# A change to a kernel

A Trainium2 kernel in raw Bass. Each change is traced through the code before it is run; then its result is given, and at the end why.

## The inputs

From the reference program:

~~~python
kernel_name = 'mk_recurrent_d1_jaxref_r8_d65e1a'
~~~

The reference program's inputs, by name, type and shape:

~~~text
L0_attn_x: float32 [4, 512, 128]
L0_attn_Wq: float32 [128, 4096]
L0_attn_Wk: float32 [128, 4096]
L0_attn_Wv: float32 [128, 4096]
L0_attn_Wo: float32 [4096, 128]
L0_attn_bo: float32 [128]
L0_ffn_wqkv: float32 [2, 128, 1536]
L0_ffn_q_scale: float32 [2, 64]
L0_ffn_k_scale: float32 [2, 64]
L0_ffn_wo: float32 [2, 512, 128]
L0_ffn_ln_g: float32 [2, 128]
L0_ffn_ln_b: float32 [2, 128]
L0_ffn_w1: float32 [2, 128, 682]
L0_ffn_b1: float32 [2, 682]
L0_ffn_w2: float32 [2, 341, 128]
L0_ffn_b2: float32 [2, 128]
~~~

## The kernel

This version passes the check below. Parts that the changes do not touch are left out, as marked.

~~~python
import concourse.bass as bass
# ... lines 2 to 11 stand in the diff
LH, LD = 64, 64
LSCALE = LD ** -0.5
LEPS = 1e-6
DEPTH, FH, FD, WIN = 2, 8, 64, 64
INNER = FH * FD
HID = int(DIM * 4 * 2 / 3)
QK_SCALE = 8.0
# ... lines 19 to 21 left out
RSQRT_GUESS = 0x5F3759DF + 1
CT = 64
CHUNKS = TOKENS // (2 * CT)
HALF = P // 2
# ... lines 26 to 31 stand in the diff
def nth(i, per_turn, k=0):
    return i * per_turn + k + 1
def wait_alone(engine, semaphore, value):
    engine.wait_ge(semaphore, value)
    engine.nop(nofuse=True)
RSQRT_STEPS = 11
def rsqrt(nc, dve, y, x, work, stepped, before):
    steps = [lambda: nc.vector.tensor_scalar(work.bitcast(I32), x.bitcast(I32), 1, -1,
                                             ALU.logical_shift_right, ALU.bitwise_xor),
             lambda: nc.vector.tensor_scalar(y.bitcast(I32), work.bitcast(I32), RSQRT_GUESS, None, ALU.add)]
    for _ in range(3):
        steps += [lambda: nc.vector.scalar_tensor_tensor(out=work, in0=y, scalar=-0.5, in1=y,
                                                         op0=ALU.mult, op1=ALU.mult),
                  lambda: nc.vector.tensor_tensor(work, work, x, ALU.mult),
                  lambda: nc.vector.scalar_tensor_tensor(out=y, in0=work, scalar=1.5, in1=y,
                                                         op0=ALU.add, op1=ALU.mult)]
    for k, step in enumerate(steps):
        step().then_inc(stepped, 1)
        dve.wait_ge(stepped, before + k + 1)
# ... lines 51 to 78 stand in the diff
            return ctx.enter_context(nc.sbuf_tensor(name, shape, FP32))
        def sem(name):
            return ctx.enter_context(nc.semaphore(name))
        xc = sb("xc", [P, CHUNKS, DIM])
        xsq = sb("xsq", [P, CHUNKS, DIM])
        stat = sb("stat", [P, 4, CHUNKS])
        x_in = sem("x_in")
# ... lines 86 to 92 stand in the diff
        @block.sync
        def _(sp):
            for h in range(2):
                sp.dma_start(x_tok[h * HALF:(h + 1) * HALF, :, :], x_by_chunk[h]).then_inc(x_in, 16)
        @block.gpsimd
        def _(pool):
            nc.gpsimd.memset(ident[:, :], 0.0).then_inc(ident_zero, 1)
            pool.wait_ge(ident_zero, 1)
            nc.gpsimd.affine_select(out=ident[:, :], in_=ident[:, :], compare_op=ALU.not_equal, fill=1.0,
                                    base=0, pattern=[[-1, P]], channel_multiplier=1).then_inc(ident_ready, 1)
        @block.vector
        def _(dve):
            dve.wait_ge(x_in, 32)
            nc.vector.reduce_sum(stat[:, 0, :], x_tok[:, :, :], AX_X).then_inc(stat_step, 1)
            dve.wait_ge(stat_step, 1)
            nc.vector.tensor_scalar(stat[:, 1, :], stat[:, 0, :], 1.0 / DIM, None, ALU.mult).then_inc(stat_step, 1)
            dve.wait_ge(stat_step, 2)
            nc.vector.tensor_tensor(xc[:, :, :], x_tok[:, :, :], per_token(1), ALU.subtract).then_inc(centred, 1)
            dve.wait_ge(squared, 1)
            nc.vector.reduce_sum(stat[:, 2, :], xsq[:, :, :], AX_X).then_inc(stat_step, 1)
            dve.wait_ge(stat_step, 3)
            nc.vector.tensor_scalar(stat[:, 3, :], stat[:, 2, :], 1.0 / DIM, LN_EPS, ALU.mult, ALU.add) \
                .then_inc(stat_step, 1)
# ... lines 116 to 133 stand in the diff
            pe.wait_ge(xn_ready, 1)
            for c in range(CHUNKS):
                turn = nc.tensor.transpose(psum[:, c // 4, (c % 4) * P:(c % 4 + 1) * P], xc[:, c, :], ident[:, :])
                if c % 4 == 3:
                    turn.then_inc(turned, 1)
def gate_branch(nc, keep, wqkv, q_scale, k_scale, fwo, ln_g, ln_b, w1, b1, w2, b2, rot, lin_w):
    res, gate, ident, psum = (keep[n] for n in ("res", "gate", "ident", "psum"))
    with ExitStack() as ctx:
        def sb(name, shape):
            return ctx.enter_context(nc.sbuf_tensor(name, shape, FP32))
        def sem(name):
            return ctx.enter_context(nc.semaphore(name))
        wqkv_sb = sb("wqkv_sb", [P, 3 * INNER])
        fwo_sb = sb("fwo_sb", [P, INNER // P, DIM])
        w1_sb = sb("w1_sb", [P, 2 * HID])
        w2_sb = sb("w2_sb", [P, len(HID_TILES), DIM])
        qk_gain = sb("qk_gain", [P, 2, FD])
        lng_sb, lnb_sb, b2_sb = sb("lng_sb", [P, 1]), sb("lnb_sb", [P, 1]), sb("b2_sb", [P, 1])
# ... lines 152 to 157 stand in the diff
        v_tok = sb("v_tok", [P, QT, INNER])
        k_t = sb("k_t", [P, FH // 2, WIN + SEQ])
        o_t = sb("o_t", [P, FH // 2, SEQ])
        qk_sq = sb("qk_sq", [P, 2 * FH, FD])
# ... lines 162 to 169 left out
        s_stat = sb("s_stat", [P, 4, FH])
        p_own = sb("p_own", [P, FH, P])
        p_prev = sb("p_prev", [P, FH, P])
# ... lines 173 to 186 stand in the diff
        qkn_ready, cos_ready, sin_ready, rot_ready = (sem("qkn_ready"), sem("cos_ready"),
                                                      sem("sin_ready"), sem("rot_ready"))
        qk_turned, qkt_ready = sem("qk_turned"), sem("qkt_ready")
        sim_ready, masked_ready, max_ready, negmax_ready = (sem("sim_ready"), sem("masked_ready"),
                                                            sem("max_ready"), sem("negmax_ready"))
        exp_ready, rsum_ready, prob_ready = sem("exp_ready"), sem("rsum_ready"), sem("prob_ready")
# ... lines 193 to 195 left out
        hsq_ready, var_ready, rstd_ready, hn_ready = (sem("hsq_ready"), sem("var_ready"),
# ... lines 197 to 203 left out
        block = ctx.enter_context(nc.Block())
        NF = len(HID_TILES)
        LAYER_DMAS = 2 + 1 + NF + 2 + 3 + 2 * NF
        G_BANK = [6, 0, 1]
        A_BANK = [3, 4, 5]
        @block.sync
        def _(sp):
            sp.dma_start(rot_sb[:, :, :, :, :].rearrange("p a b t d -> p (a b t d)"), rot).then_inc(tab_in, 16)
            with sp.Fori(0, DEPTH) as layer:
                sp.wait_ge(unit_done, nth(layer, BATCH, BATCH - 1))
                def load(dst, src):
                    sp.dma_start(dst, src).then_inc(w_in, 16)
                load(wqkv_sb[:, :], wqkv[layer])
                for n, scale in enumerate((q_scale, k_scale)):
                    load(qk_gain[:, n, :], scale[layer].partition_broadcast(P))
                load(fwo_sb[:, :, :], fwo[layer].rearrange("(c p) n -> p c n", p=P))
                load(w1_sb[:, :], w1[layer])
                for f, (f0, m) in enumerate(HID_TILES):
                    load(w2_sb[0:m, f, :], w2[layer][f0:f0 + m, :])
                    for part in range(2):
                        load(b1_sb[0:m, part, f:f + 1],
# ... lines 225 to 232 stand in the diff
            nc.gpsimd.memset(k_t[:, :, 0:WIN], 0.0).then_inc(consts, 1)
            nc.gpsimd.memset(prob[:, :, 0:WIN], 0.0).then_inc(consts, 1)
            nc.gpsimd.memset(mask[:, :, :], 0.0).then_inc(consts, 1)
            pool.wait_ge(consts, 4)
            nc.gpsimd.affine_select(out=mask[:, :, :], in_=mask[:, :, :], compare_op=ALU.is_ge, fill=MASKED,
                                    base=0, pattern=[[0, 2], [1, KEYS]], channel_multiplier=-1).then_inc(consts, 1)
            pool.wait_ge(consts, 5)
            nc.gpsimd.affine_select(out=mask[:, :, :], in_=mask[:, :, :], compare_op=ALU.is_ge, fill=MASKED,
                                    base=WIN, pattern=[[0, 2], [-1, KEYS]], channel_multiplier=1).then_inc(consts, 1)
            pool.wait_ge(consts, 6)
            nc.gpsimd.memset(mask[:, 0, 0:WIN], MASKED).then_inc(consts, 1)
            with pool.Fori(0, UNITS) as u:
                for t in range(QT):
                    def rotate(t):
                        pool.wait_ge(qkn_ready, nth(u, QT, t))
                        for half in range(2):
                            to = slice(half * 32, half * 32 + 32)
                            of = slice(32 - half * 32, 64 - half * 32)
                            table = rot_gain[:, 1, :, t, to].unsqueeze(2).broadcast_to([P, 2, FH, 32])
                            part = nc.gpsimd.tensor_tensor(
                                qk_sin[:, :, to].rearrange("p (a h) d -> p a h d", a=2),
                                qk_n[:, :, of].rearrange("p (a h) d -> p a h d", a=2), table, ALU.mult)
                        part.then_inc(sin_ready, 1)
                    if t == 0:
                        rotate(0)
                    if t + 1 < QT:
                        rotate(t + 1)
                    pool.wait_ge(rsum_ready, nth(u, QT, t))
# ... lines 261 to 266 stand in the diff
            def square_and_values(u, t):
                act.wait_ge(qkv_ready, nth(u, QT, t))
                nc.scalar.activation(qk_sq[:, :, :].rearrange("p h d -> p (h d)"),
                                     psum[:, 0:2, :].rearrange("p a n -> p (a n)"), ACT.Square).then_inc(sq_ready, 1)
                nc.scalar.activation(v_tok[:, t, :], psum[:, 2, :], ACT.Copy).then_inc(v_ready, 1)
# ... lines 272 to 276 left out
            with act.Fori(0, DEPTH) as layer:
                wait_alone(act, w_in, nth(layer, LAYER_DMAS * 16, LAYER_DMAS * 16 - 1))
                with act.Fori(0, BATCH) as b:
# ... lines 280 to 282 left out
                    for t in range(QT):
# ... lines 284 to 286 left out
                        for s in range(FH):
                            e = nc.scalar.activation(prob[:, s, WIN:], s_mask[:, s, :], ACT.Exp,
                                                     bias=s_stat[:, 1, s:s + 1], scale=QK_SCALE,
# ... lines 290 to 294 left out
                        nc.scalar.activation(p_own[:, :, :].rearrange("p h n -> p (h n)"),
                                             psum[:, 3:5, :].rearrange("p a n -> p (a n)"), ACT.Copy) \
                            .then_inc(pown_ready, 1)
                    act.wait_ge(hc_ready, nth(u, 1))
                    nc.scalar.activation(hsq[:, :], hc[:, :], ACT.Square).then_inc(hsq_ready, 1)
# ... lines 300 to 310 stand in the diff
            chunks = v_tok[:, :, :].rearrange("p b t -> p (b t)").rearrange("p (c h s) -> p c h s", h=2, s=CT)
            nc.scalar.activation(chunks, by_chunk, ACT.Silu).then_inc(silu_ready, 1)
            for g in range(CHUNKS // 4):
                act.wait_ge(gate_turned, g + 1)
                nc.scalar.activation(gate[:, 4 * g:4 * g + 4, :].rearrange("p c n -> p (c n)"), psum[:, g, :],
                                     ACT.Copy).then_inc(gate_ready, 1)
        @block.vector
        def _(dve):
# ... lines 319 to 346 left out
            with dve.Fori(0, DEPTH) as layer:
# ... lines 348 to 358 left out
                with dve.Fori(0, BATCH) as b:
# ... lines 360 to 397 left out
                    nc.vector.scalar_tensor_tensor(out=std[:, :], in0=rstd[:, :], scalar=-0.5, in1=rstd[:, :],
                                                   op0=ALU.mult, op1=ALU.mult).then_inc(refine, 1)
                    dve.wait_ge(refine, nth(u, 3, 1))
                    nc.vector.tensor_tensor(std[:, :], std[:, :], var[:, :], ALU.mult).then_inc(refine, 1)
                    dve.wait_ge(refine, nth(u, 3, 2))
# ... lines 403 to 418 stand in the diff
            def project(u, t):
                if t:
                    pe.wait_ge(v_ready, nth(u, QT, t - 1))
                    pe.wait_ge(qkt_ready, nth(u, QT, t - 1))
                for n in range(3):
                    last = nc.tensor.matmul(psum[:, n, :], h_t[:, t * P:(t + 1) * P],
                                            wqkv_sb[:, n * INNER:(n + 1) * INNER], start=True, stop=True)
                last.then_inc(qkv_ready, 1)
            def turn_qk(u, t):
                pe.wait_ge(rot_ready, nth(u, QT, t))
                for n in range(2):
                    for pair in range(FH // 2):
                        pairs = qk_rot[:, n * FH + 2 * pair:n * FH + 2 * pair + 2, :]
                        last = nc.tensor.transpose(psum[:, n, pair * P:(pair + 1) * P],
                                                   pairs.rearrange("p h d -> p (h d)"), ident[:, :])
                last.then_inc(qk_turned, 1)
            with pe.Fori(0, DEPTH) as layer:
                wait_alone(pe, w_in, nth(layer, LAYER_DMAS * 16, LAYER_DMAS * 16 - 1))
                with pe.Fori(0, BATCH) as b:
# ... lines 438 to 475 left out
                    for pair in range(FH // 2):
                        last = nc.tensor.matmul(psum[:, 2, :], fwo_sb[:, pair, :], o_t[:, pair, :],
# ... lines 478 to 489 left out
                    for f, (f0, m) in enumerate(HID_TILES):
                        pe.wait_ge(ffn_ready, nth(u, NF, f))
                        last = nc.tensor.matmul(psum[:, 2, :], w2_sb[0:m, f, :], ffn[0:m, f, :],
                                                start=(f == 0), stop=(f == NF - 1))
                    last.then_inc(w2_ready, 1)
            pe.wait_ge(silu_ready, 1)
            chunks = v_tok[:, :, :].rearrange("p b (c n) -> p (b c) n", n=P)
            for c in range(CHUNKS):
# ... lines 498 to 539 stand in the diff
        block = ctx.enter_context(nc.Block())
# ... lines 541 to 546 stand in the diff
            for jb in range(2):
                for ib in range(2):
                    p0 = jb * HALF + ib * 32
                    sp.dma_start(wo_sb[p0:p0 + 32, :, :], rows[jb, ib]).then_inc(wo_in, 16)
            sp.dma_start(bo_sb[:, :], bo.partition_broadcast(P)).then_inc(wo_in, 16)
            out_by_chunk = out.rearrange("b t d -> (b t) d").rearrange("(h c s) d -> h c s d", h=2, s=CT)
# ... lines 553 to 574 stand in the diff
                pool.wait_ge(y_chain, nth(c, 2))
# ... lines 576 to 607 stand in the diff
                        nc.vector.tensor_scalar(k_acc[:, :, :], slot("k", g), 0.0, None, ALU.max).then_inc(read["k"], 1)
                    else:
                        dve.wait_ge(read["k"], nth(c, NG, g - 1))
                        nc.vector.scalar_tensor_tensor(out=k_acc[:, :, :], in0=slot("k", g), scalar=0.0,
                                                       in1=k_acc[:, :, :], op0=ALU.max, op1=ALU.add) \
                            .then_inc(read["k"], 1)
# ... lines 614 to 638 stand in the diff
                    dve.wait_ge(recip_ready, nth(c, NT, g))
                    for half in range(2):
                        for par in range(2):
                            rows = slice(half * HALF, (half + 1) * HALF)
                            s0 = half * CT + g * GROUP
                            dst = o_s[par * HALF:(par + 1) * HALF, :, s0:s0 + GROUP].rearrange("p j s -> p s j")
                            last = nc.vector.tensor_tensor(
# ... lines 646 to 699 stand in the diff
    half = np.arange(0, FD, 2, dtype=f32)
    inv_freq = (f32(1.0) / np.power(f32(10000.0), half / f32(FD), dtype=f32)).astype(f32)
    t = np.arange(SEQ, dtype=f32)
# ... lines 703 to 706 left out
    scale = np.power(base[None, :], power[:, None], dtype=f32)
    scale = np.concatenate([scale, scale], axis=-1)
# ... lines 709 to 734 left out
~~~

## The check

Each version is built for the chip and then run in the instruction-level simulator with its race detector on. The run must end, and the outputs must be finite and agree with the reference within bounds. A version can fail by a data race, a semaphore race, a deadlock, NaN or inf, wrong values, a read of memory that it has not written, or a refusal by the build. The simulator fills memory that was never written with NaN and refuses most reads of bytes that still belong to an earlier tile.

## Change 1, to the kernel above

~~~diff
--- before.py
+++ after.py
@@ -2,10 +2,12 @@
 from concourse import mybir
 from contextlib import ExitStack
 FP32 = mybir.dt.float32
+FP16 = mybir.dt.float16
 I32 = mybir.dt.int32
 ALU = mybir.AluOpType
 ACT = mybir.ActivationFunctionType
 AX_X = mybir.AxisListType.X
+REDUCE_MAX = bass.bass_isa.ReduceOp.max
 BATCH, SEQ, DIM = 4, 512, 128
 TOKENS = BATCH * SEQ
 P = 128
@@ -26,6 +28,10 @@
 QT = SEQ // P
 UNITS = DEPTH * BATCH
 HID_TILES = [(f * P, min(P, HID - f * P)) for f in range(-(-HID // P))]
+W_TOP = 8
+K_SHIFT = 2.0 ** -(W_TOP + 7 + 6)
+WORK = LH * CT + (LH + 2) * CT + LH * CT
+assert WORK >= 3 * LH * LD
 KEYS = WIN + P
 def head_of(slot):
     return 4 * (slot // 4) + (slot // 2) % 2 + 2 * (slot % 2)
@@ -51,28 +57,28 @@
 def build(nc, x, wq, wk, wv, wo, bo, wqkv, q_scale, k_scale, fwo, ln_g, ln_b,
           w1, b1, w2, b2, rot, out):
     with ExitStack() as ctx:
-        def sb(name, shape, scope=ctx):
-            return scope.enter_context(nc.sbuf_tensor(name, shape, FP32))
-        def sem(name):
-            return ctx.enter_context(nc.semaphore(name))
+        def sb(name, shape, dtype=FP32, scope=ctx):
+            return scope.enter_context(nc.sbuf_tensor(name, shape, dtype))
         keep = {
             "x_tok": sb("x_tok", [P, CHUNKS, DIM]),
-            "xn_t": sb("xn_t", [P, TOKENS]),
-            "res": sb("res", [P, BATCH, SEQ]),
+            "xn_parts": sb("xn_parts", [P, 2, TOKENS], FP16),
             "gate": sb("gate", [P, CHUNKS, DIM]),
             "ident": sb("ident", [P, P]),
-            "wq": sb("wq_sb", [P, LH * LD]),
-            "wk": sb("wk_sb", [P, LH * LD]),
-            "wv": sb("wv_sb", [P, LH * LD]),
+            "peak": sb("peak", [P, 4]),
+            "work": sb("work", [P, WORK]),
             "psum": ctx.enter_context(nc.psum_tensor("psum", [P, 8, 512], FP32)),
-            "lin_w_in": sem("lin_w_in"),
+            "lin_w_in": ctx.enter_context(nc.semaphore("lin_w_in")),
         }
-        normalise_input(nc, keep, x)
-        gate_branch(nc, keep, wqkv, q_scale, k_scale, fwo, ln_g, ln_b, w1, b1, w2, b2, rot,
-                    (wq, wk, wv))
+        with ExitStack() as scope:
+            keep["res"] = sb("res", [P, BATCH, SEQ], FP32, scope)
+            normalise_input(nc, keep, x)
+            gate_branch(nc, keep, wqkv, q_scale, k_scale, fwo, ln_g, ln_b, w1, b1, w2, b2, rot, (wq, wk, wv))
+        keep["w_parts"] = sb("w_parts", [P, 3, 2, LH * LD], FP16)
+        keep["scale"] = sb("scale", [P, 3, 4])
+        split_weights(nc, keep)
         linear_branch(nc, keep, wo, bo, out)
 def normalise_input(nc, keep, x):
-    x_tok, xn_t, res, ident, psum = (keep[n] for n in ("x_tok", "xn_t", "res", "ident", "psum"))
+    x_tok, xn_parts, res, ident, psum = (keep[n] for n in ("x_tok", "xn_parts", "res", "ident", "psum"))
     x_by_chunk = x.rearrange("b t d -> (b t) d").rearrange("(h c s) d -> h s c d", h=2, s=CT)
     with ExitStack() as ctx:
         def sb(name, shape):
@@ -86,7 +92,7 @@
         ident_zero, ident_ready = sem("ident_zero"), sem("ident_ready")
         stat_step, rsqrt_step = sem("stat_step"), sem("input_rsqrt_step")
         centred, squared, xn_ready = sem("centred"), sem("squared"), sem("xn_ready")
-        turned, xn_t_ready = sem("turned"), sem("xn_t_ready")
+        turned, xn_t_ready, high_ready = sem("turned"), sem("xn_t_ready"), sem("high_ready")
         block = ctx.enter_context(nc.Block())
         def per_token(row):
             return stat[:, row, :].unsqueeze(2).broadcast_to([P, CHUNKS, DIM])
@@ -116,18 +122,21 @@
             dve.wait_ge(stat_step, 4)
             rsqrt(nc, dve, stat[:, 0, :], stat[:, 3, :], stat[:, 1, :], rsqrt_step, 0)
             nc.vector.tensor_tensor(xc[:, :, :], xc[:, :, :], per_token(0), ALU.mult).then_inc(xn_ready, 1)
+            dve.wait_ge(high_ready, 1)
+            nc.vector.tensor_tensor(xn_parts[:, 1, :], res[:, :, :].rearrange("p b t -> p (b t)"),
+                                    xn_parts[:, 0, :], ALU.subtract)
         @block.scalar
         def _(act):
             act.wait_ge(centred, 1)
             nc.scalar.activation(xsq[:, :, :], xc[:, :, :], ACT.Square).then_inc(squared, 1)
-            by_chunk = xn_t[:, :].rearrange("p (h c s) -> p c h s", h=2, s=CT)
+            flat = res[:, :, :].rearrange("p b t -> p (b t)")
+            by_chunk = flat.rearrange("p (h c s) -> p c h s", h=2, s=CT)
             for g in range(CHUNKS // 4):
                 act.wait_ge(turned, g + 1)
                 src = psum[:, g, :].rearrange("p (c h s) -> p c h s", c=4, h=2)
                 nc.scalar.activation(by_chunk[:, 4 * g:4 * g + 4], src, ACT.Copy).then_inc(xn_t_ready, 1)
             act.wait_ge(xn_t_ready, CHUNKS // 4)
-            nc.scalar.activation(res[:, :, :].rearrange("p b t -> p (b t)"), xn_t[:, :], ACT.Copy) \
-                .then_inc(xn_t_ready, 1)
+            nc.scalar.activation(xn_parts[:, 0, :], flat, ACT.Copy).then_inc(high_ready, 1)
         @block.tensor
         def _(pe):
             pe.wait_ge(ident_ready, 1)
@@ -152,6 +161,7 @@
         b1_sb = sb("b1_sb", [P, 2, len(HID_TILES)])
         rot_sb = sb("rot_sb", [P, 2, 2, QT, FD])
         rot_gain = sb("rot_gain", [P, 2, 2, QT, FD])
+        largest = sb("largest", [P, 3])
         mean_w = sb("mean_w", [P, P])
         mask = sb("mask", [P, 2, KEYS])
         h_t = sb("h_t", [P, SEQ])
@@ -173,14 +183,12 @@
         h2 = sb("h2", [P, SEQ])
         hc = sb("hc", [P, SEQ])
         hsq = sb("hsq", [P, SEQ])
+        std = hsq
         rstd = sb("rstd", [P, SEQ])
-        std = sb("std", [P, SEQ])
         var = sb("var", [P, SEQ])
-        hn = sb("hn", [P, SEQ])
-        gelu = sb("gelu", [P, len(HID_TILES), SEQ])
         ffn = sb("ffn", [P, len(HID_TILES), SEQ])
         tab_in, w_in = sem("tab_in"), sem("w_in")
-        consts = sem("consts")
+        consts, largest_ready = sem("consts"), sem("largest_ready")
         gain_ready = sem("gain_ready")
         h_ready, qkv_ready = sem("h_ready"), sem("qkv_ready")
         sq_ready, v_ready, ss_ready, floor_ready = sem("sq_ready"), sem("v_ready"), sem("ss_ready"), sem("floor_ready")
@@ -225,8 +233,8 @@
                              b1[layer][part * HID + f0:part * HID + f0 + m].unsqueeze(1))
                 for dst, src in ((lng_sb, ln_g), (lnb_sb, ln_b), (b2_sb, b2)):
                     load(dst[:, :], src[layer].unsqueeze(1))
-            for dst, src in zip(("wk", "wv", "wq"), (lin_w[1], lin_w[2], lin_w[0])):
-                sp.dma_start(keep[dst][:, :], src).then_inc(keep["lin_w_in"], 16)
+            for n, src in enumerate(lin_w):
+                sp.dma_start(raw_weights(keep, n), src).then_inc(keep["lin_w_in"], 16)
         @block.gpsimd
         def _(pool):
             nc.gpsimd.memset(mean_w[:, :], 1.0 / DIM).then_inc(consts, 1)
@@ -261,6 +269,8 @@
                     nc.gpsimd.tensor_tensor(prob[:, :, WIN:], prob[:, :, WIN:],
                                             s_stat[:, 3, :].unsqueeze(2).broadcast_to([P, FH, KEYS]),
                                             ALU.mult).then_inc(prob_ready, 1)
+            pool.wait_ge(largest_ready, 3)
+            nc.gpsimd.partition_all_reduce(keep["peak"][:, 0:3], largest[:, :], P, REDUCE_MAX)
         @block.scalar
         def _(act):
             act.wait_ge(consts, 7)
@@ -300,11 +310,11 @@
                     act.wait_ge(var_kept, nth(u, 1))
                     nc.scalar.activation(std[:, :], var[:, :], ACT.Sqrt).then_inc(std_ready, 1)
                     act.wait_ge(hn_ready, nth(u, 1))
-                    nc.scalar.activation(h2[:, :], hn[:, :], ACT.Identity, bias=lnb_sb[:, 0:1],
+                    nc.scalar.activation(h2[:, :], hc[:, :], ACT.Identity, bias=lnb_sb[:, 0:1],
                                          scale=lng_sb[:, 0:1]).then_inc(hln_ready, 1)
                     for f, (f0, m) in enumerate(HID_TILES):
                         act.wait_ge(hidden_ready, nth(u, NF, f))
-                        nc.scalar.activation(gelu[0:m, f, :], psum[0:m, G_BANK[f], :], ACT.Gelu,
+                        nc.scalar.activation(ffn[0:m, f, :], psum[0:m, G_BANK[f], :], ACT.Gelu,
                                              bias=b1_sb[0:m, 1, f:f + 1]).then_inc(gelu_ready, 1)
             act.wait_ge(unit_done, BATCH + UNITS)
             by_chunk = res[:, :, :].rearrange("p b t -> p (b t)").rearrange("p (h c s) -> p c h s", h=2, s=CT)
@@ -403,16 +413,20 @@
                     nc.vector.scalar_tensor_tensor(out=rstd[:, :], in0=std[:, :], scalar=1.5, in1=rstd[:, :],
                                                    op0=ALU.add, op1=ALU.mult).then_inc(rstd_ready, 1)
                     dve.wait_ge(rstd_ready, nth(u, 1))
-                    nc.vector.tensor_tensor(hn[:, :], hc[:, :], rstd[:, :], ALU.mult).then_inc(hn_ready, 1)
+                    nc.vector.tensor_tensor(hc[:, :], hc[:, :], rstd[:, :], ALU.mult).then_inc(hn_ready, 1)
                     for f, (f0, m) in enumerate(HID_TILES):
                         dve.wait_ge(gelu_ready, nth(u, NF, f))
                         nc.vector.scalar_tensor_tensor(out=ffn[0:m, f, :], in0=psum[0:m, A_BANK[f], :],
-                                                       scalar=b1_sb[0:m, 0, f:f + 1], in1=gelu[0:m, f, :],
+                                                       scalar=b1_sb[0:m, 0, f:f + 1], in1=ffn[0:m, f, :],
                                                        op0=ALU.add, op1=ALU.mult).then_inc(ffn_ready, 1)
                     dve.wait_ge(w2_ready, nth(u, 1))
                     nc.vector.scalar_tensor_tensor(out=res[:, b, :], in0=psum[:, 2, :], scalar=b2_sb[:, 0:1],
                                                    in1=res[:, b, :], op0=ALU.add, op1=ALU.add).then_inc(unit_done, 1)
                     wait_alone(dve, unit_done, nth(u, 1) + BATCH)
+            dve.wait_ge(keep["lin_w_in"], 3 * 16)
+            for n in range(3):
+                nc.vector.tensor_reduce(largest[:, n:n + 1], raw_weights(keep, n), AX_X, ALU.max,
+                                        apply_absolute_value=True).then_inc(largest_ready, 1)
         @block.tensor
         def _(pe):
             pe.wait_ge(consts, 7)
@@ -498,42 +512,86 @@
                 last = nc.tensor.transpose(psum[:, c // 4, (c % 4) * P:(c % 4 + 1) * P], chunks[:, c, :], ident[:, :])
                 if c % 4 == 3:
                     last.then_inc(gate_turned, 1)
+def raw_weights(keep, n):
+    return keep["work"][:, n * LH * LD:(n + 1) * LH * LD]
+def split_weights(nc, keep):
+    peak, w_parts, scale = keep["peak"], keep["w_parts"], keep["scale"]
+    with ExitStack() as ctx:
+        def sem(name):
+            return ctx.enter_context(nc.semaphore(name))
+        scale_step, scale_ready, high_ready, low_ready = (sem("scale_step"), sem("scale_ready"),
+                                                          sem("w_high_ready"), sem("w_low_ready"))
+        block = ctx.enter_context(nc.Block())
+        @block.vector
+        def _(dve):
+            steps = [
+                lambda: nc.vector.tensor_scalar(scale[:, :, 1], peak[:, 0:3], 2.0 ** -60, None, ALU.max),
+                lambda: nc.vector.tensor_scalar(scale[:, :, 2].bitcast(I32), scale[:, :, 1].bitcast(I32),
+                                                0x7F800000, None, ALU.bitwise_and),
+                lambda: nc.vector.tensor_scalar(scale[:, :, 3], scale[:, :, 2], 2.0 ** (1 - W_TOP), None, ALU.mult),
+                lambda: nc.vector.reciprocal(scale[:, :, 0], scale[:, :, 3])]
+            for k, step in enumerate(steps):
+                step().then_inc(scale_step, 1)
+                dve.wait_ge(scale_step, k + 1)
+            dve.nop().then_inc(scale_ready, 1)
+            nc.vector.tensor_tensor(scale[:, 0, 1:2], scale[:, 0, 0:1], scale[:, 1, 0:1], ALU.mult) \
+                .then_inc(scale_step, 1)
+            dve.wait_ge(scale_step, 5)
+            nc.vector.tensor_scalar(scale[:, 0, 2:3], scale[:, 0, 1:2], LEPS / LSCALE * K_SHIFT, None, ALU.mult)
+            for k, n in enumerate((1, 2, 0)):
+                dve.wait_ge(high_ready, k + 1)
+                nc.vector.scalar_tensor_tensor(out=w_parts[:, n, 1, :], in0=raw_weights(keep, n),
+                                               scalar=scale[:, n, 0:1], in1=w_parts[:, n, 0, :],
+                                               op0=ALU.mult, op1=ALU.subtract)
+        @block.scalar
+        def _(act):
+            act.wait_ge(scale_ready, 1)
+            for n in (1, 2, 0):
+                nc.scalar.activation(w_parts[:, n, 0, :], raw_weights(keep, n), ACT.Identity,
+                                     scale=scale[:, n, 0:1]).then_inc(high_ready, 1)
 def linear_branch(nc, keep, wo, bo, out):
-    x_tok, xn_t, gate, psum = (keep[n] for n in ("x_tok", "xn_t", "gate", "psum"))
-    wq_sb, wk_sb, wv_sb, lin_w_in = keep["wq"], keep["wk"], keep["wv"], keep["lin_w_in"]
+    x_tok, xn_parts, gate, psum = (keep[n] for n in ("x_tok", "xn_parts", "gate", "psum"))
+    w_parts, scale, work = keep["w_parts"], keep["scale"], keep["work"]
     PAIRS = LH // 2
     GROUP = 8
     NG = PAIRS // GROUP
     NT = CT // GROUP
     SLOTS = 3
-    USES = [("k", g) for g in range(NG)] + [("v", g) for g in range(NG)] + [("sum", 0)] \
-        + [("q", g) for g in range(NG)] + [("out", g) for g in range(NT)]
+    HIGH, LOW = 0, 1
+    PASSES = [(HIGH, HIGH), (HIGH, LOW), (LOW, HIGH)]
+    USES = [("sum", 0)] + [("q", g) for g in range(NG)] + [("k", g) for g in range(NG)] \
+        + [("out", g) for g in range(NT)] + [("v", g) for g in range(NG)]
     assert len(USES) % SLOTS == 0
     PER = {"k": NG, "v": NG, "sum": 1, "q": NG, "out": NT}
     with ExitStack() as ctx:
-        def sb(name, shape):
-            return ctx.enter_context(nc.sbuf_tensor(name, shape, FP32))
+        def sb(name, shape, dtype=FP32):
+            return ctx.enter_context(nc.sbuf_tensor(name, shape, dtype))
         def sem(name):
             return ctx.enter_context(nc.semaphore(name))
+        q_f = work[:, 0:CT * LH].rearrange("p (s i) -> p s i", i=LH)
+        v_f = work[:, CT * LH:CT * (2 * LH + 2)].rearrange("p (s j) -> p s j", j=LH + 2)
+        o_s = work[:, CT * (2 * LH + 2):WORK].rearrange("p (j t) -> p j t", t=P)
         wo_sb = sb("wo_sb", [P, PAIRS, DIM])
         bo_sb = sb("bo_sb", [P, DIM])
         pair_sum = sb("pair_sum", [P, 2, HALF])
-        x_chunk = sb("x_chunk", [P, 2, CT])
+        x_kv = sb("x_kv", [P, 2, 2, CT], FP16)
+        x_q = sb("x_q", [P, 2, 2, CT], FP16)
         k_acc = sb("k_acc", [P, GROUP, P])
         k_heads = sb("k_heads", [P, P])
-        k_sum = sb("k_sum", [P, P])
-        q_s = sb("q_s", [P, CT, LH])
-        v_s = sb("v_s", [P, CT, LH + 2])
+        k_sum = sb("k_sum", [P, CT])
+        q_parts = sb("q_parts", [P, 2, CT, 2, LH], FP16)
+        v_parts = sb("v_parts", [P, 2, CT, LH + 2], FP16)
         denom = sb("denom", [P, 2, GROUP])
-        o_s = sb("o_s", [P, PAIRS, P])
         y_sb = sb("y_sb", [P, DIM])
         y_step = sb("y_step", [P, 2, DIM])
-        o_tok = sb("o_tok", [P, CHUNKS, DIM])
         wo_in, consts = sem("lin_wo_in"), sem("lin_consts")
-        x_ready = sem("lin_x_ready")
+        xkv_ready, xq_ready = sem("xkv_ready"), sem("xq_ready")
         filled = {kind: sem(f"{kind}_filled") for kind in PER}
         read = {kind: sem(f"{kind}_read") for kind in PER}
-        k_part, k_heads_ready, k_sum_ready = sem("k_part"), sem("k_heads_ready"), sem("k_sum_ready")
+        k_heads_ready = sem("k_heads_ready")
+        q_scaled, q_high, q_low, v_high, v_low = (sem("q_scaled"), sem("q_high"), sem("q_low"),
+                                                  sem("v_high"), sem("v_low"))
+        CONSTS = 3 + 2 + 4 + 1
         denom_ready, recip_ready = sem("denom_ready"), sem("recip_ready")
         y_filled, y_ready, y_used, y_chain = sem("y_filled"), sem("y_ready"), sem("y_used"), sem("y_chain")
         o_ready, stored = sem("o_ready"), sem("stored")
@@ -541,6 +599,8 @@
         def slot(kind, g):
             first = 2 * (USES.index((kind, g)) % SLOTS)
             return psum[:, first:first + 2, :].rearrange("p a (n c) -> p (a n) c", c=P)
+        def heads_of(buffer, g):
+            return buffer.rearrange("p s (a n) -> p s a n", a=2)[:, :, :, g * GROUP:(g + 1) * GROUP]
         @block.sync
         def _(sp):
             rows = wo.rearrange("(ia ib ja jb) n -> jb ib ia ja n", ia=LH // 2, ib=2, ja=LH // 2, jb=2)
@@ -553,22 +613,45 @@
             with sp.Fori(0, CHUNKS) as c:
                 sp.wait_ge(o_ready, c + 1)
                 for h in range(2):
-                    sp.dma_start(out_by_chunk[h, c], o_tok[h * HALF:(h + 1) * HALF, c, :]).then_inc(stored, 16)
+                    sp.dma_start(out_by_chunk[h, c], x_tok[h * HALF:(h + 1) * HALF, c, :]).then_inc(stored, 16)
             sp.wait_ge(stored, CHUNKS * 2 * 16)
         @block.gpsimd
         def _(pool):
+            by_chunk = xn_parts[:, :, :].rearrange("p a (h c s) -> p a c h s", h=2, s=CT)
+            def take_tokens(dst, c, ready):
+                for part in (HIGH, LOW):
+                    last = nc.gpsimd.tensor_copy(dst[:, part], by_chunk[:, part, c])
+                last.then_inc(ready, 1)
+            take_tokens(x_kv, 0, xkv_ready)
+            take_tokens(x_q, 0, xq_ready)
             nc.gpsimd.memset(pair_sum[:, :, :], 0.0).then_inc(consts, 1)
-            nc.gpsimd.memset(v_s[:, :, LH:LH + 1], 1.0).then_inc(consts, 1)
-            pool.wait_ge(consts, 2)
+            nc.gpsimd.memset(v_parts[:, HIGH, :, LH:LH + 1], 1.0).then_inc(consts, 1)
+            nc.gpsimd.memset(v_parts[:, LOW, :, LH:LH + 1], 0.0).then_inc(consts, 1)
+            pool.wait_ge(consts, 3)
             for k, base in enumerate((0, -HALF)):
                 nc.gpsimd.affine_select(out=pair_sum[:, :, :], in_=pair_sum[:, :, :], compare_op=ALU.not_equal,
                                         fill=1.0, base=base, pattern=[[0, 2], [-1, HALF]],
                                         channel_multiplier=1).then_inc(consts, 1)
-                pool.wait_ge(consts, 3 + k)
+                pool.wait_ge(consts, 4 + k)
+            for part in (HIGH, LOW):
+                for half in range(2):
+                    zeros = q_parts[half * HALF:(half + 1) * HALF, part, :, 1 - half, :]
+                    nc.gpsimd.memset(zeros, 0.0).then_inc(consts, 1)
             pool.nop().then_inc(y_used, 1)
-            by_chunk = xn_t[:, :].rearrange("p (h c s) -> p c h s", h=2, s=CT)
-            nc.gpsimd.tensor_copy(x_chunk[:, :, :], by_chunk[:, 0]).then_inc(x_ready, 1)
-            pool.wait_ge(wo_in, 5 * 16)
+            def low_of_v(c):
+                for g in range(NG):
+                    pool.wait_ge(v_high, nth(c, NG, g))
+                    nc.gpsimd.tensor_tensor(heads_of(v_parts[:, LOW, :, 0:LH], g), heads_of(v_f[:, :, 0:LH], g),
+                                            heads_of(v_parts[:, HIGH, :, 0:LH], g), ALU.subtract).then_inc(v_low, 1)
+            def low_of_q(c):
+                for g in range(NG):
+                    pool.wait_ge(q_high, nth(c, NG, g))
+                    for half in range(2):
+                        rows = slice(half * HALF, (half + 1) * HALF)
+                        last = nc.gpsimd.tensor_tensor(heads_of(q_parts[rows, LOW, :, half, :], g),
+                                                       heads_of(q_f[rows], g),
+                                                       heads_of(q_parts[rows, HIGH, :, half, :], g), ALU.subtract)
+                    last.then_inc(q_low, 1)
             def finish(c):
                 pool.wait_ge(y_ready, c + 1)
                 nc.gpsimd.tensor_tensor(y_step[:, 0, :], y_sb[:, :], bo_sb[:, :], ALU.add).then_inc(y_chain, 1)
@@ -576,32 +659,60 @@
                 pool.nop().then_inc(y_used, 1)
                 nc.gpsimd.tensor_tensor(y_step[:, 1, :], y_step[:, 0, :], gate[:, c, :], ALU.mult).then_inc(y_chain, 1)
                 pool.wait_ge(y_chain, nth(c, 2, 1))
-                nc.gpsimd.tensor_tensor(o_tok[:, c, :], y_step[:, 1, :], x_tok[:, c, :], ALU.add).then_inc(o_ready, 1)
+                nc.gpsimd.tensor_tensor(x_tok[:, c, :], y_step[:, 1, :], x_tok[:, c, :], ALU.add).then_inc(o_ready, 1)
+            low_of_v(0)
+            pool.wait_ge(wo_in, 5 * 16)
             with pool.Fori(0, CHUNKS - 1) as c:
-                pool.wait_ge(filled["q"], nth(c, NG, NG - 1))
-                nc.gpsimd.tensor_copy(x_chunk[:, :, :], by_chunk[:, c + 1]).then_inc(x_ready, 1)
+                wait_alone(pool, filled["v"], nth(c, NG, NG - 1))
+                take_tokens(x_kv, c + 1, xkv_ready)
+                low_of_q(c)
+                take_tokens(x_q, c + 1, xq_ready)
+                low_of_v(c + 1)
                 finish(c)
+            low_of_q(CHUNKS - 1)
             finish(CHUNKS - 1)
         @block.scalar
         def _(act):
-            act.wait_ge(consts, 4)
-            with act.Fori(0, CHUNKS) as c:
+            def take_v(c):
                 for g in range(NG):
                     act.wait_ge(filled["v"], nth(c, NG, g))
                     for half in range(2):
                         for par in range(2):
                             src = slot("v", g)[par * HALF:(par + 1) * HALF, :, half * CT:(half + 1) * CT]
                             j0 = par * PAIRS + g * GROUP
-                            dst = v_s[half * HALF:(half + 1) * HALF, :, j0:j0 + GROUP].rearrange("p s j -> p j s")
+                            dst = v_f[half * HALF:(half + 1) * HALF, :, j0:j0 + GROUP].rearrange("p s j -> p j s")
                             last = nc.scalar.activation(dst, src, ACT.Copy)
                     last.then_inc(read["v"], 1)
+                    act.wait_ge(read["v"], nth(c, NG, g))
+                    nc.scalar.activation(heads_of(v_parts[:, HIGH, :, 0:LH], g), heads_of(v_f[:, :, 0:LH], g),
+                                         ACT.Copy).then_inc(v_high, 1)
+            def take_q(c):
+                for g in range(NG):
+                    act.wait_ge(filled["q"], nth(c, NG, g))
+                    for half in range(2):
+                        for par in range(2):
+                            src = slot("q", g)[par * HALF:(par + 1) * HALF, :, half * CT:(half + 1) * CT]
+                            i0 = par * PAIRS + g * GROUP
+                            dst = q_f[half * HALF:(half + 1) * HALF, :, i0:i0 + GROUP].rearrange("p s i -> p i s")
+                            last = nc.scalar.activation(dst, src, ACT.Relu)
+                    last.then_inc(read["q"], 1)
+            def take_y(c):
                 act.wait_ge(y_filled, c + 1)
                 act.wait_ge(y_used, c + 1)
                 nc.scalar.activation(y_sb[:, :], psum[:, 6, 0:DIM], ACT.Copy).then_inc(y_ready, 1)
+            take_v(0)
+            with act.Fori(0, CHUNKS - 1) as c:
+                take_q(c)
+                take_v(c + 1)
+                take_y(c)
+            take_q(CHUNKS - 1)
+            take_y(CHUNKS - 1)
         @block.vector
         def _(dve):
-            dve.nop().then_inc(read["out"], NT)
-            with dve.Fori(0, CHUNKS) as c:
+            dve.wait_ge(wo_in, 5 * 16)
+            nc.vector.tensor_scalar(wo_sb[:, :, :], wo_sb[:, :, :], scale[:, 2, 3:4], None, ALU.mult) \
+                .then_inc(consts, 1)
+            def sum_k(c):
                 for g in range(NG):
                     dve.wait_ge(filled["k"], nth(c, NG, g))
                     if g == 0:
@@ -614,25 +725,29 @@
                 dve.wait_ge(read["k"], nth(c, NG, NG - 1))
                 nc.vector.reduce_sum(k_heads[:, :], k_acc[:, :, :].rearrange("p n t -> p t n"), AX_X) \
                     .then_inc(k_heads_ready, 1)
+            def scale_q(c):
                 dve.wait_ge(filled["sum"], c + 1)
-                nc.vector.tensor_scalar(k_sum[:, :], slot("sum", 0)[:, 0, :], LSCALE, None, ALU.mult) \
-                    .then_inc(read["sum"], 1)
+                for half in range(2):
+                    rows = slice(half * HALF, (half + 1) * HALF)
+                    last = nc.vector.tensor_scalar(k_sum[rows, :], slot("sum", 0)[rows, 0, half * CT:(half + 1) * CT],
+                                                   K_SHIFT, None, ALU.mult)
+                last.then_inc(read["sum"], 1)
                 dve.wait_ge(read["sum"], c + 1)
                 for g in range(NG):
-                    dve.wait_ge(filled["q"], nth(c, NG, g))
+                    dve.wait_ge(read["q"], nth(c, NG, g))
+                    of_group = heads_of(q_f, g)
+                    nc.vector.tensor_tensor(of_group, of_group, k_sum[:, :].unsqueeze(2).unsqueeze(3)
+                                            .broadcast_to([P, CT, 2, GROUP]), ALU.mult).then_inc(q_scaled, 1)
+                    dve.wait_ge(q_scaled, nth(c, NG, g))
                     for half in range(2):
-                        for par in range(2):
-                            rows, toks = slice(par * HALF, (par + 1) * HALF), slice(half * CT, (half + 1) * CT)
-                            i0 = par * PAIRS + g * GROUP
-                            dst = q_s[half * HALF:(half + 1) * HALF, :, i0:i0 + GROUP].rearrange("p s i -> p i s")
-                            last = nc.vector.scalar_tensor_tensor(
-                                out=dst, in0=slot("q", g)[rows, :, toks], scalar=0.0,
-                                in1=k_sum[rows, toks].unsqueeze(1).broadcast_to([HALF, GROUP, CT]),
-                                op0=ALU.max, op1=ALU.mult)
-                    last.then_inc(read["q"], 1)
+                        rows = slice(half * HALF, (half + 1) * HALF)
+                        last = nc.vector.tensor_copy(heads_of(q_parts[rows, HIGH, :, half, :], g),
+                                                     heads_of(q_f[rows], g))
+                    last.then_inc(q_high, 1)
+            def take_out(c):
                 for g in range(NT):
                     dve.wait_ge(filled["out"], nth(c, NT, g))
-                    nc.vector.tensor_scalar(denom[:, 0, :], slot("out", g)[:, :, LH], LEPS, None, ALU.add) \
+                    nc.vector.tensor_scalar(denom[:, 0, :], slot("out", g)[:, :, LH], scale[:, 0, 2:3], None, ALU.add) \
                         .then_inc(denom_ready, 1)
                     dve.wait_ge(denom_ready, nth(c, NT, g))
                     nc.vector.reciprocal(denom[:, 1, :], denom[:, 0, :]).then_inc(recip_ready, 1)
@@ -646,54 +761,69 @@
                                 dst, slot("out", g)[rows, :, par * PAIRS:(par + 1) * PAIRS],
                                 denom[rows, 1, :].unsqueeze(2).broadcast_to([HALF, GROUP, PAIRS]), ALU.mult)
                     last.then_inc(read["out"], 1)
+            sum_k(0)
+            with dve.Fori(0, CHUNKS - 1) as c:
+                scale_q(c)
+                sum_k(c + 1)
+                take_out(c)
+            scale_q(CHUNKS - 1)
+            take_out(CHUNKS - 1)
         @block.tensor
         def _(pe):
-            pe.wait_ge(lin_w_in, 3 * 16)
-            pe.wait_ge(wo_in, 5 * 16)
-            pe.wait_ge(consts, 4)
-            weights = {"k": wk_sb, "v": wv_sb, "q": wq_sb}
-            with pe.Fori(0, CHUNKS) as c:
-                def slot_free(kind, g):
-                    n = USES.index((kind, g))
-                    before, i = USES[n - SLOTS]
-                    if n < SLOTS:
-                        wait_alone(pe, read["out"], nth(c, NT, i))
-                    elif before == "out":
-                        wait_alone(pe, read["out"], nth(c, NT, i) + NT)
-                    else:
-                        wait_alone(pe, read[before], nth(c, PER[before], i))
-                def project(kind):
-                    for g in range(NG):
-                        slot_free(kind, g)
-                        for n in range(GROUP):
-                            cols = slice((g * GROUP + n) * P, (g * GROUP + n + 1) * P)
-                            last = nc.tensor.matmul(slot(kind, g)[:, n, :], weights[kind][:, cols],
-                                                    x_chunk[:, :, :].rearrange("p h s -> p (h s)"),
-                                                    start=True, stop=True)
-                        last.then_inc(filled[kind], 1)
-                pe.wait_ge(x_ready, c + 1)
-                project("k")
-                project("v")
-                slot_free("sum", 0)
+            weights = {"q": 0, "k": 1, "v": 2}
+            tokens = {"q": x_q, "k": x_kv, "v": x_kv}
+            def slot_free(kind, g, c):
+                n = USES.index((kind, g))
+                before, i = USES[n - SLOTS]
+                ahead = 1 if before in ("k", "v") and n >= SLOTS else 0
+                pe.wait_ge(read[before], nth(c + ahead, PER[before], i))
+            def project(kind, c, free):
+                for g in range(NG):
+                    free(g)
+                    for n in range(GROUP):
+                        cols = slice((g * GROUP + n) * P, (g * GROUP + n + 1) * P)
+                        for k, (a, b) in enumerate(PASSES):
+                            last = nc.tensor.matmul(slot(kind, g)[:, n, :], w_parts[:, weights[kind], a, cols],
+                                                    tokens[kind][:, b].rearrange("p h s -> p (h s)"),
+                                                    start=(k == 0), stop=(k == len(PASSES) - 1))
+                    last.then_inc(filled[kind], 1)
+            def turn(c, last_turn):
+                slot_free("sum", 0, c)
                 pe.wait_ge(k_heads_ready, c + 1)
                 nc.tensor.matmul(slot("sum", 0)[:, 0, :], pair_sum[:, :, :].rearrange("p a d -> p (a d)"),
                                  k_heads[:, :], start=True, stop=True).then_inc(filled["sum"], 1)
-                project("q")
-                pe.wait_ge(read["q"], nth(c, NG, NG - 1))
-                wait_alone(pe, read["v"], nth(c, NG, NG - 1))
+                pe.wait_ge(xq_ready, c + 1)
+                project("q", c, lambda g: slot_free("q", g, c))
+                if not last_turn:
+                    pe.wait_ge(xkv_ready, c + 2)
+                    project("k", c + 1, lambda g: slot_free("k", g, c))
+                pe.wait_ge(q_low, nth(c, NG, NG - 1))
+                pe.wait_ge(v_low, nth(c, NG, NG - 1))
                 for g in range(NT):
-                    slot_free("out", g)
+                    if not last_turn or g >= SLOTS:
+                        slot_free("out", g, c)
                     for n in range(GROUP):
-                        for half in range(2):
-                            rows = slice(half * HALF, (half + 1) * HALF)
-                            last = nc.tensor.matmul(slot("out", g)[rows, n, 0:LH + 1], q_s[rows, g * GROUP + n, :],
-                                                    v_s[rows, g * GROUP + n, 0:LH + 1], start=True, stop=True)
+                        for k, (a, b) in enumerate(PASSES):
+                            last = nc.tensor.matmul(slot("out", g)[:, n, 0:LH + 1],
+                                                    q_parts[:, a, g * GROUP + n].rearrange("p h i -> p (h i)"),
+                                                    v_parts[:, b, g * GROUP + n, 0:LH + 1],
+                                                    start=(k == 0), stop=(k == len(PASSES) - 1))
                     last.then_inc(filled["out"], 1)
-                pe.wait_ge(read["out"], nth(c, NT, NT - 1) + NT)
+                if not last_turn:
+                    project("v", c + 1, lambda g: slot_free("v", g, c))
+                pe.wait_ge(read["out"], nth(c, NT, NT - 1))
                 for n in range(PAIRS):
                     last = nc.tensor.matmul(psum[:, 6, 0:DIM], o_s[:, n, :], wo_sb[:, n, :],
                                             start=(n == 0), stop=(n == PAIRS - 1))
                 last.then_inc(y_filled, 1)
+            pe.wait_ge(xkv_ready, 1)
+            pe.wait_ge(consts, CONSTS)
+            project("k", 0, lambda g: g == SLOTS and pe.wait_ge(read["k"], 1))
+            project("v", 0, lambda g: pe.wait_ge(*((read["v"], 1) if g == SLOTS else
+                                                   (read["k"], NG if g == 0 else g + 1))))
+            with pe.Fori(0, CHUNKS - 1) as c:
+                turn(c, False)
+            turn(CHUNKS - 1, True)
 def rotary_tables():
     import numpy as np
     f32 = np.float32
~~~

### Trace

1. Hunks in order.
   - Constants: FP16, REDUCE_MAX, W_TOP=8, K_SHIFT=2^-21, WORK=4096+4224+4096=12416, against 3·4096=12288.
   - `build`: `xn_t` becomes fp16 `xn_parts`; three weight buffers become `work`; `res` gets a shorter scope; `w_parts` and `scale` are allocated after it; `split_weights` is added.
   - `normalise_input`: transposed tokens go into `res`, then high and low fp16 parts; `high_ready` is new.
   - `gate_branch`: `std = hsq`; `hn` goes into `hc`, `gelu` into `ffn`; raw weights load into `work`; `largest`, `largest_ready` and a `partition_all_reduce` are added.
   - `split_weights`: new block with `scale_step`, `scale_ready`, `high_ready`.
   - `linear_branch`: new USES order over PSUM slots (banks 0–5), `q_f`, `v_f`, `o_s` inside `work`, three-pass fp16 matmuls, `CONSTS`, rewritten loops on Pool, ACT, DVE and PE, output written into `x_tok`.

2. Space in the linear stage. Kept: 8192 (x_tok) + 8192 (xn_parts) + 8192 (gate) + 512 + 16 + 49664 (work) + 49152 (w_parts) + 48 = 123968 bytes. Linear: 16384 + 512 + 512 + 512 + 512 + 4096 + 512 + 256 + 32768 + 16896 + 64 + 512 + 1024 = 74560. The sum is 198528, below the roughly 208 KiB (212992) that the Trainium skill's SBUF page gives as usable. The gate stage loses `hn`, `gelu`, `std` and gains 512 bytes in `work`; it shrinks.

3. Is `xn_parts` ordered in `normalise_input`? ACT waits `xn_t_ready` at 4 (CHUNKS=16) before the high copy; DVE waits `high_ready` at 1 before subtracting. DVE's read of `res` is thereby also behind ACT's four writes. The dropped fifth increment of `xn_t_ready` had no waiter in this function.

4. Do the aliases in `gate_branch` hold? `std` is written after `var_kept`, when the mean of `hsq` has already left the PE. The next Square of `hc` by ACT comes after ACT waited `hn_ready`, which follows DVE's last read of `std`. `ffn` is overwritten by Gelu after the next unit's `hidden_ready`; those matmuls are issued after the w2 matmuls, and matmuls complete in program order. `hc` in place: ACT's Square precedes the variance on which `rstd` depends. The chains close, as far as the printed lines show.

5. Peaks and scales. The DMAs fill `work` columns 0..12287; DVE waits 48, reduces, and increments `largest_ready` three times; Pool waits 3. In `split_weights` each step waits for its predecessor, and the `nop` carrying `scale_ready` comes after the wait for step 4, so it is not an early signal. ACT reads only column 0, which DVE no longer writes. Algebra: q·k_sum carries s_q·s_k·K_SHIFT without LSCALE, and the epsilon becomes LEPS/LSCALE·K_SHIFT·s_q·s_k, matching. The factor of v is undone by `scale[:, 2, 3:4]` on `wo_sb`. Weights stay under 2^8 in magnitude, so fp16 does not overflow there.

6. PSUM slots. USES indices: sum 0, q 1–4, k 5–8, out 9–16, v 17–20; 21 entries, divisible by 3. First turn: sum takes slot 0 after v1 (`read["v"]`≥2), q0 after v2, q1 after v3, q2 after sum, q3 after q0. k3 of chunk 1 waits k0 with `ahead`=1, that is `read["k"]`≥5. out0 waits k1 of the next chunk, ≥6. v0 waits out5. In the prologue k3 waits one k read, v0 waits 4, v1 2, v2 3, v3 one v read. Middle turn c=7 only adds 7·PER. The last turn skips k and v, and its first three outs follow q and sum in slots 0, 1, 2.

7. Could out0–out2 of the last turn overwrite unread q2, q3 or q1? `pe.wait_ge(q_low, nth(c, NG, NG - 1))` at 64 implies every q_high, hence every `read["q"]`. Closed by that line.

8. Does any engine wait in a circle? PE in turn c needs `xkv_ready` c+2, made by Pool in trip c after finish(c-1). That needs `y_filled` c, at the end of turn c-1, and ACT's take_y(c-1) after take_v(c), whose `filled["v"]` comes from the same turn c-1. DVE's sum_k(c+1) precedes take_out(c), as PE issues k before out. No circle. Bank 6 is rewritten only after finish of the previous chunk, since Pool reaches the next `xkv_ready`, or the last `q_low`, behind it.

9. Reuse of `q_f`, `v_f`, `q_parts`, `v_parts`. New writes of chunk c+1 wait a `filled` that PE issues after waiting `q_low` and `v_low` of chunk c. The q_parts high write waits `filled["sum"]` c+2, behind the out matmuls. `o_s` is rewritten behind `filled["out"]`, behind the y matmuls. These close.

10. `consts` in `linear_branch`. Pool increments it: three memsets, then `pool.wait_ge(consts, 3)`, an affine_select, `pool.wait_ge(consts, 4 + k)` with values 4 and 5, then four zero memsets. That is nine. The tenth comes from another engine: DVE runs `dve.wait_ge(wo_in, 5 * 16)`, then the scaling of `wo_sb` with `.then_inc(consts, 1)`. PE's `pe.wait_ge(consts, CONSTS)` takes the full 10 and is sound in total.

11. Is DVE's increment ordered after Pool's partial waits? DVE's only wait before it is `wo_in`, fed by the five SP loads of this block. SP prints no wait on Pool before them, and Pool waits `wo_in` only later, after low_of_v(0). So nothing orders the increment against Pool's waits for 3, 4 and 5. With two memsets done and DVE's increment in, 3 is met while the third memset is outstanding. With all three memsets and DVE's increment, 4 is met while the first affine_select is still writing `pair_sum`, and the second reads it in place.

12. Does Pool's own order rescue that? The Trainium skill's GPSIMD page says that consecutive Pool instructions are not a barrier between cores; here each core does keep its own partitions, so data might survive. The wait is still meetable by increments from two engines, and the increment is unordered with it. Before the change Pool alone incremented `consts`, and ACT and PE waited for its total of 4. The suspicion stands.

13. Other semaphores. `y_used`, `xkv_ready`, `xq_ready`, `q_low`, `v_low` come from Pool only; `q_scaled` and `q_high` from DVE; `v_high`, `read["q"]` and `read["v"]` from ACT. `wo_in` is awaited only at its total. No second mixed counter appears.

14. Weighing. Space, slots, loops, reuse and scaling close. The one fault is `consts` in `linear_branch`, incremented by DVE without order against Pool's waits for 3, 4 and 5. Typical timing probably lets Pool go first, so values would likely be right, but a race detector judges order, and this order is absent on every schedule. The forecast is a semaphore race on `consts`, early in the last block; any data race on `pair_sum` follows from it.

Verdict before the run: it fails with a semaphore race (chance of passing: 10 in 100).

### Result

The version failed with a semaphore race.

~~~text
SemaphoreRace: DVE (I-1492) increments semaphore 168:lin_consts from 9 to 10 and is not ordered after Pool (I-1229)'s wait for it >= 3, which can be met by Pool (I-1223) (incremented it to 1), Pool (I-1224) (incremented it to 2), Pool (I-1225) (incremented it to 3) and also by Pool (I-1223) (incremented it to 1), Pool (I-1224) (incremented it to 2) and this update: on hardware the wait may pass after either.
~~~

## Trying a fix

Step 11 found it: DVE I-1492, the scaling of `wo_sb`, raises `lin_consts` unordered with Pool I-1229's wait for 3, which I-1223 to I-1225 should fill. A repair needs a separate semaphore for DVE, with PE waiting for nine on `consts` and one on it.

~~~diff
--- before.py
+++ after.py
@@ -585,5 +585,5 @@
         y_sb = sb("y_sb", [P, DIM])
         y_step = sb("y_step", [P, 2, DIM])
-        wo_in, consts = sem("lin_wo_in"), sem("lin_consts")
+        wo_in, consts, wo_scaled = sem("lin_wo_in"), sem("lin_consts"), sem("wo_scaled")
         xkv_ready, xq_ready = sem("xkv_ready"), sem("xq_ready")
         filled = {kind: sem(f"{kind}_filled") for kind in PER}
@@ -592,5 +592,5 @@
         q_scaled, q_high, q_low, v_high, v_low = (sem("q_scaled"), sem("q_high"), sem("q_low"),
                                                   sem("v_high"), sem("v_low"))
-        CONSTS = 3 + 2 + 4 + 1
+        CONSTS = 3 + 2 + 4
         denom_ready, recip_ready = sem("denom_ready"), sem("recip_ready")
         y_filled, y_ready, y_used, y_chain = sem("y_filled"), sem("y_ready"), sem("y_used"), sem("y_chain")
@@ -712,5 +712,5 @@
             dve.wait_ge(wo_in, 5 * 16)
             nc.vector.tensor_scalar(wo_sb[:, :, :], wo_sb[:, :, :], scale[:, 2, 3:4], None, ALU.mult) \
-                .then_inc(consts, 1)
+                .then_inc(wo_scaled, 1)
             def sum_k(c):
                 for g in range(NG):
@@ -819,4 +819,5 @@
             pe.wait_ge(xkv_ready, 1)
             pe.wait_ge(consts, CONSTS)
+            pe.wait_ge(wo_scaled, 1)
             project("k", 0, lambda g: g == SLOTS and pe.wait_ge(read["k"], 1))
             project("v", 0, lambda g: pe.wait_ge(*((read["v"], 1) if g == SLOTS else
~~~

Only Pool now raises `consts`, so its waits for 3, 4 and 5 count Pool's own instructions, and PE's total of nine equals three memsets, two selects and four zero memsets. PE still waits for the scaled `wo_sb`, through one increment on `wo_scaled`. One more semaphore is needed; the message's number 168 leaves room below 256. The main risk is a later fault in the long reordered loops that the early stop hid. Chance of passing: 77 in 100.

The patched version failed with a data race.

~~~text
RaceCondition: Serialization hazard (Pool instruction with Q7 core 4 reading SBUF partitions 64-79 then Pool instruction with Q7 core 0 reading SBUF partitions 64-79): the earlier instruction is Pool instruction #140 and engine Pool is only synchronized with Pool instructions through #133 when the current instruction issues; two Q7 cores both reading, or both writing, the same 16 SBUF partitions at the same time can corrupt data and hang the Pool engine (seen on trn2 hardware). Make the Pool engine wait for the earlier instruction's completion before it issues the current one.
Earlier instruction:
I-1269 :  PL TensorCopy out=[dt.float16@x_kv_set+128:[[256, 128], [1, 128]]] in=[dt.float16@xn_parts_set:R[Pool_tmp_1274][[4096, 128], [1024, 2], [1, 64]]]  update:S[xkv_ready]++1
Current instruction:
[cut]
~~~

### A second try, on top of the first

The `lin_consts` race is gone; a fault that it hid now shows. Pool instruction #140 (I-1269), the second copy of a `take_tokens(x_kv, ...)`, spans 128 partitions, so core 4 reads 64-79. The current instruction's text is cut; the upper half of `low_of_q` fits it: its operands start at partition 64, so core 0 reads 64-79. Pool waits for `q_high` there, which does not cover the copy; it is ordered only through #133. Change 1 set this off with the half-height subtracts. The same slip stands twice more: `take_tokens(x_q, ...)` follows those subtracts unwaited, and the last `low_of_q` follows the final addition of `finish`. A repair must wait for completion at all three joints; `xkv_ready`, `q_low` and `o_ready` already count it.

~~~diff
--- before.py
+++ after.py
@@ -666,8 +666,11 @@
                 wait_alone(pool, filled["v"], nth(c, NG, NG - 1))
                 take_tokens(x_kv, c + 1, xkv_ready)
+                pool.wait_ge(xkv_ready, c + 2)
                 low_of_q(c)
+                wait_alone(pool, q_low, nth(c, NG, NG - 1))
                 take_tokens(x_q, c + 1, xq_ready)
                 low_of_v(c + 1)
                 finish(c)
+            pool.wait_ge(o_ready, CHUNKS - 1)
             low_of_q(CHUNKS - 1)
             finish(CHUNKS - 1)
~~~

In trip c the `x_kv` copy raises `xkv_ready` to c+2, four subtract groups bring `q_low` to 4(c+1), and 15 trips leave `o_ready` at 15, so each wait counts earlier Pool work and cannot deadlock. The last `finish` is already behind `q_low` through `y_ready`, and `low_of_v(0)` is behind the zero memsets through PE's wait on `consts`. No space is added. A further hidden fault in later turns, or in the values, remains the risk. Chance of passing: 77 in 100.

The patched version passed the check.

The patched version passed the check, which confirms the repair in the simulator; it was not run on a chip. The patch cures both faults. The first try was too strict in saying that a repair needs a separate semaphore: DVE could also have waited for Pool's nine increments of `consts` before adding its own, which would order that increment after Pool's waits. No run tested the three Pool waits one at a time. They give up Pool's overlap of one instruction with the next at these joints, and the wait on `xkv_ready` also holds the lower half of the first subtract, whose cores keep the partitions that they have in the copy.

## Why change 1 failed

An increment that could meet a wait early must be ordered after that wait, or after the increments that the wait counted. Before the change Pool alone incremented `consts`, so its partial waits counted only its own work.

The second rule is for Pool: the cores are counted from the start partition of the operand, so a full-height instruction and one that starts at partition 64 give the same 16 partitions to different cores. Two cores both reading, or both writing, them at the same time can corrupt data or hang the engine. Pool therefore has to wait for the earlier one. A wait on another engine's semaphore helps only where that engine's work is itself ordered after the Pool instruction.

On the chip the harm of the first fault depends on which wait is met early (not run). An early 3 still implies that the `pair_sum` memset is complete if Pool instructions finish in order. An early 4 lets the second `affine_select` start before the first completes, on the same partitions of the same cores, while the stale reads that the Trainium skill's GPSIMD page describes are between different cores; whether data would suffer there is unclear. An early 5 lets the zero memset of `q_parts` that starts at partition 64 be issued before the second `affine_select` completes, so cores 0 to 3 may write partitions 64-127 while cores 4 to 7 still write them, which is the second hazard. The second hazard is real on trn2.

The trace in hindsight. The forecast was right about the first failure, a semaphore race on `consts`; steps 10 and 11 decided it. Step 14 was false in calling it the one fault. Step 9 followed the reuse of buffers, and step 12 took each core to keep its own partitions; that holds for the full-height `affine_select`s it speaks of, but not for the zero memsets that start at partition 64, nor for the upper half of `low_of_q`; the trace examined the cores of neither. Recounted and correct are the 198528 bytes, the 21 USES, the slot waits 5 and 6, and `q_low` at 64. Step 4 rested partly on left-out lines about `var_kept` and `hidden_ready`; the patched version keeps those aliases and passes in the simulator. Step 12's doubt whether data would suffer stays open for the two `affine_select`s; it missed the early 5, which exposes the zero memsets to the second hazard.

To carry over. When a change adds an increment from another engine to a counter that one engine already steps through with partial waits, check for each of those waits that the new increment is ordered after the wait or after the increments that it counts; a sound total at the last waiter does not cover them.
